# A change to a kernel

A Trainium2 kernel in raw Bass. Each change is traced through the code before it is run; then its result is given, and at the end why.

## The inputs

The reference program's inputs, by name, type and shape:

~~~text
L0_attn_x: float32 [32, 256, 128]
L0_attn_W_in: float32 [128, 512]
L0_attn_W_delta: float32 [256, 256]
L0_attn_b_delta: float32 [256]
L0_attn_W_B: float32 [256, 16]
L0_attn_W_C: float32 [256, 16]
L0_attn_A_log: float32 [256, 16]
L0_attn_D_param: float32 [256]
L0_attn_W_out: float32 [256, 128]
L0_ffn_Wg: float32 [8, 128]
L0_ffn_routing_bias: float32 [8]
L0_ffn_W1: float32 [8, 341, 128]
L0_ffn_W2: float32 [8, 341, 128]
L0_ffn_W3: float32 [8, 128, 341]
L0_ffn_Ws1: float32 [341, 128]
L0_ffn_Ws2: float32 [341, 128]
L0_ffn_Ws3: float32 [128, 341]
~~~

## The kernel

This version passes the check below. Parts that the changes do not touch are left out, as marked.

~~~python
import concourse.bass as bass
from concourse import mybir
from contextlib import ExitStack
F32 = mybir.dt.float32
F32R = mybir.dt.float32r
ALU = mybir.AluOpType
ACT = mybir.ActivationFunctionType
AX = mybir.AxisListType
P = 128
SEQ = 256
TOK = 512
TT = TOK // P
DI = 256
NH = DI // P
NS = 16
GN = 2
NG = NS // GN
NU = NG * NH
E = 8
NX = E + 1
TOPK = 4
HID = 341
NK = 24
HIDDEN = NK * P
EPS = 1e-5
GROUP = 3
GROUP_TILES = 8
GROUPS = NX // GROUP
GROUP_HID = GROUP * HID
def group_pieces():
    pieces = []
    for e in range(GROUP):
        for k in range(HID * e // P, -(-HID * (e + 1) // P)):
            pieces.append((e, k, max(HID * e, P * k), min(HID * (e + 1), P * (k + 1))))
    return pieces
PIECES = group_pieces()
PAIRS = len(PIECES)
NPAIR = GROUPS * PAIRS
TILES = [[(GROUP_TILES * grp + k, PAIRS * grp + n) for n, (of, k, _, _) in enumerate(PIECES) if of == e]
         for grp in range(GROUPS) for e in range(GROUP)]
LAST_EXPERT = [max(e for e in range(NX) if k in dict(TILES[e])) for k in range(NK)]
DA_RING = 8
HB_RING = 4
BB_RING = 4
GATED_RING = 8
S_RING = 3
GATE_STEPS = 12
ABSENT = -3.0e38
CHOSEN = 3.0e38
TABLE_OF = {"soft": "natural_log_exp_and_others", "decay": "natural_log_exp_and_others",
            "gate_exp": "natural_log_exp_and_others", "wi": "silu_and_others", "wi_res": "silu_and_others",
            "silu": "silu_and_others"}
EV_STEPS = 1 + E * TT
W3_STEPS = NX * TT
SP_ORDER = """
c:bbc.3.4.5.6.7 c:load_cur.0 d:b_out.0 m:load_x.0 d:bbc.0.1.2 b:store.0
"""
PE_ORDER = """
b:w3.30 d:turn.0 b:w3.31 d:turn.1.2 b:w3.32 d:turn.3 c:x1T.0 b:w3.33.34.35 d:turn.4 c:h12.0 d:turn.5 c:h12.1
c:gate.0 c:h12.2.3 d:wi_res.0 c:w3.0.1.2.3 d:turn.6.7 c:h12.4.5 d:turn.8 c:h12.6 d:turn.9 c:h12.7 c:w3.4.5.6
d:turn.10 c:h12.8 d:turn.11 c:w3.7 c:h12.9 d:turn.12 c:h12.10 d:turn.13 c:h12.11 d:wi_res.1 c:h12.12 c:w3.8.9.10
d:turn.14.15 c:w3.11 c:h12.13 e:xT.0 d:turn.16 c:h12.14 d:turn.17.18 c:w3.12.13.14.15 e:wi.0 c:h12.15.16
d:turn.19 e:wi.1 d:turn.20 c:h12.17 d:turn.21.22 c:w3.16.17.18 d:turn.23 e:bt.0 c:w3.19 e:dz.0 c:h12.18 e:dz.1
d:turn.24 c:w3.20 d:turn.25 c:w3.21 c:h12.19 c:w3.22 d:turn.26.27 c:w3.23 c:h12.20 d:turn.28.29.30 c:h12.21
d:turn.31 c:h12.22 d:yT.0 c:w3.24 d:yT.1 c:w3.25 e:ct.0 c:w3.26.27 c:h12.23 d:wo.0 c:w3.28.29
"""
ACT_ORDER = """
c:gate_exp.0 d:decay.9 c:silu.3 d:ud.0 c:silu.4.5.6.7 d:ud.1 d:decay.10 d:wi_res.0 c:silu.8.9.10.11.12
d:wi_res.1 d:decay.11.12 c:silu.13.14 e:xT.0 e:wi.0 c:silu.15 e:wi.1 c:silu.16.17 d:decay.13.14.15 e:bt.0 m:xn.0
e:zb.0 c:silu.18 e:zb.1 e:soft.0 c:silu.19.20.21.22 e:decay.0.1.2 c:silu.23 e:decay.3.4.5 e:first.0.1 e:decay.6
d:x1n.0 e:decay.7 d:x1T.0 d:xh.0 d:silu.0.1.2 e:decay.8
"""
DVE_ORDER = """
d:scan.2.3 c:xl.0 d:sum.3.4 b:ev.8 d:sum.5 c:gated.0.1 c:gate.0 c:gated.2 d:scan.4.5 c:gated.3 d:sum.6 c:ev.0
c:gated.4 d:sum.7.8 c:gated.5.6 d:sum.9 c:ginv.0 d:scan.6 c:gated.7 d:scan.7 d:sum.10 c:gated.8 d:sum.11 c:ev.1
c:gated.9 d:sum.12 c:gated.10 d:sum.13 d:scan.8 c:gated.11 d:scan.9 c:gated.12 d:sum.14.15 c:ev.2 d:sum.16
c:gated.13.14 d:sum.17 d:scan.10.11 d:sum.18 c:gated.15 c:ev.3 d:sum.19.20.21.22 c:gated.16.17 d:scan.12
d:sum.23 c:ev.4 d:scan.13.14 d:sum.24.25 c:gated.18 d:scan.15 f:ln.0 d:sum.26.27.28 c:gated.19 d:sum.29
c:gated.20 d:sum.30.31 c:ev.5 d:z.0 c:gated.21 d:z.1 e:c.0 c:ev.6 c:gated.22 e:scan.0.1 d:x1.0 c:gated.23 c:ev.7
e:sum.2
"""
POOL_ORDER = """
c:dbu.11.12.13.14.15 d:delta.0 d:du.0 d:dbu.0.1.2 c:ymul.0 d:dbu.3 c:rstd1.0 d:dbu.4.5.6 c:gem.0 d:dbu.7
m:rstd.0 c:w.0 d:dbu.8.9.10
"""
def orders():
    steps = {}
    for engine, text in (("sp", SP_ORDER), ("pe", PE_ORDER), ("act", ACT_ORDER), ("dve", DVE_ORDER),
                         ("pool", POOL_ORDER)):
        steps[engine] = []
        for entry in text.split():
            part, step = entry.split(":")
            step, *args = step.split(".")
            steps[engine] += [(part, step, int(arg)) for arg in args]
    return steps
def mamba_moe_kernel(nc, x, w_in, w_delta, b_delta, w_b, w_c, a_log, d_param, w_out, wg_t, bias, w1_all,
                     w2_all, w3_all, sel_states, sel_experts, out):
    NT = x.shape[0] * x.shape[1] // TOK
    steps = orders()
    SIDE = ("xT", "wi", "wi_res", "dz", "bt", "ct", "yT", "wo", "x1T", "gate")
    SHIFT = {"f": 1, "m": 0, "e": -1, "d": -2, "c": -3, "b": -4}
    USED = {part for engine in steps for part, _, _ in steps[engine]}
    FIRST = -1
    LAST = NT - 1 - min(SHIFT[part] for part in USED)
    READS = {"xT": "xT", "wi": "wi", "wi_res": "wi_res", "zb": "dz", "bt": "bt", "c": "ct", "z": "yT", "x1": "wo",
             "x1T": "x1T", "gate": "gate"}
    FILLED_IN = {(step, arg): part for part, step, arg in steps["pe"] if step in SIDE}
    LATE = any(FILLED_IN[READS[step], arg] != part for engine in ("act", "dve")
               for part, step, arg in steps[engine] if step in READS)
    LOOP = (1 + LATE - min(SHIFT[part] for part in USED), NT - 1)
    def body_parts(j):
        return "".join(part for part, shift in SHIFT.items() if 0 <= j + shift < NT)
    ALL = body_parts(LOOP[0])
    def side_uses(parts):
        return [(p, s, a) for p, s, a in steps["pe"] if s in SIDE and p in parts]
    def side_before(j, looped=False):
        if looped:
            return side_before(LOOP[0]) - LOOP[0] * len(side_uses(ALL))
        return sum(len(side_uses(body_parts(i))) for i in range(FIRST, j))
    ctx = ExitStack()
    with ctx:
        def sb(name, shape, dt=F32):
            return ctx.enter_context(nc.sbuf_tensor(name, shape, dt))
        def bank(name):
            return ctx.enter_context(nc.psum_tensor(name, [P, 512], F32))
        def sem(name):
            return ctx.enter_context(nc.semaphore(name))
# ... lines 128 to 133 left out
        a_sb = sb("a_sb", [P, NH, NS])
# ... lines 135 to 138 left out
        w1h = sb("w1h", [P, HIDDEN], F32R)
        w1l = sb("w1l", [P, HIDDEN], F32R)
        w2h = sb("w2h", [P, HIDDEN], F32R)
        w2l = sb("w2l", [P, HIDDEN], F32R)
# ... lines 143 to 145 left out
        xn = sb("xn", [P, TT, P])
# ... lines 147 to 149 left out
        soft = sb("soft", [P, NH, TOK])
        delta = sb("delta", [P, NH, TOK])
        y = sb("y", [P, NH, TOK])
        du = sb("du", [P, NH, TOK])
        cbT = sb("cbT", [2 * NS, TOK])
        c_sb = sb("c_sb", [P, TT, NS])
        bbc = sb("bbc", [P, BB_RING, GN * TOK])
        decay = sb("decay", [P, DA_RING, GN, TOK])
        hb = sb("hb", [P, HB_RING, GN, TOK])
        acc = sb("acc", [P, TT, DI])
        one = sb("one", [P, 1])
        stats = {t: sb(f"stats_{t}", [P, TT, 6]) for t in ("x", "x1")}
        mv = {t: sb(f"mv_{t}", [P, TT, 2]) for t in ("x", "x1")}
        veps = {t: sb(f"veps_{t}", [P, TT]) for t in ("x", "x1")}
        negm = {t: sb(f"negm_{t}", [P, TT]) for t in ("x", "x1")}
        rstd = {t: sb(f"rstd_{t}", [P, TT]) for t in ("x", "x1")}
        shift = {t: sb(f"shift_{t}", [P, TT]) for t in ("x", "x1")}
        x1 = sb("x1", [P, TT, P])
        x1n = sb("x1n", [P, TT, P])
        x1nT = sb("x1nT", [P, TOK])
        xh = sb("xh", [P, TOK], F32R)
        xl = sb("xl", [P, TOK], F32R)
# ... lines 172 to 175 left out
        gem = sb("gem", [P, TT, E])
        gsum = sb("gsum", [P, TT])
        ginv = sb("ginv", [P, TT])
        w = sb("w", [P, TT, E])
        s = sb("s", [P, S_RING, TOK])
        gated = sb("gated", [P, GATED_RING, TOK])
        stage = gated[:, :, :].rearrange("p a t -> p (a t)")[:, 0:HIDDEN]
        stage_in = stage.rearrange("p (g c) -> p g c", g=GROUPS)[:, :, 0:GROUP_HID]
        stage_pad = stage.rearrange("p (g c) -> p g c", g=GROUPS)[:, :, GROUP_HID:]
        w3_by_group = w3_sb[:, :, :].rearrange("p (g n) d -> p g n d", g=GROUPS)
        o = sb("o", [P, TT, P])
        b_rows = nc.dram_tensor("b_rows", [NS * TOK], F32, kind="Internal").ap()
        h1_bank = [bank(f"h1_{i}") for i in range(2)]
        h2_bank = [bank(f"h2_{i}") for i in range(2)]
        eo_bank = bank("eo_bank")
        turn_bank = [bank(f"turn_{i}") for i in range(2)]
        side = bank("side")
        consts, blank = sem("consts"), sem("blank")
        small_in = sem("small_in")
        w1_in, w2_in, w3_in = sem("w1_in"), sem("w2_in"), sem("w3_in")
        a_exped, a_ready = sem("a_exped"), sem("a_ready")
        w_hi, w_lo = sem("w_hi"), sem("w_lo")
        x_in_sem, x_cur_sem, out_stored = sem("x_in_sem"), sem("x_cur_sem"), sem("out_stored")
        ln_steps = {"x": sem("ln_steps_x"), "x1": sem("ln_steps_x1")}
        rstd_steps = {"x": sem("rstd_steps_x"), "x1": sem("rstd_steps_x1")}
        xn_ready = {"x": sem("xn_ready_x"), "x1": sem("xn_ready_x1")}
        xnT_ready, wi_ready, sres_ready = sem("xnT_ready"), sem("wi_ready"), sem("sres_ready")
        side_full = sem("side_full")
        zb_ready, soft_steps, delta_ready, du_ready = (
            sem("zb_ready"), sem("soft_steps"), sem("delta_ready"), sem("du_ready"))
        cbT_ready, b_stored, c_ready = sem("cbT_ready"), sem("b_stored"), sem("c_ready")
        bbc_in = [sem(f"bbc_in_{r}") for r in range(BB_RING)]
        dbu_ready, decay_ready, scanned = sem("dbu_ready"), sem("decay_ready"), sem("scanned")
        turned, summed = sem("turned"), sem("summed")
        first_ready = sem("first_ready")
        ud_ready, z_ready, y_ready = sem("ud_ready"), sem("z_ready"), sem("y_ready")
        x1_ready, x1T_ready, xh_ready, xl_ready = sem("x1_ready"), sem("x1T_ready"), sem("xh_ready"), sem("xl_ready")
        gate_steps, gex_ready, gem_ready, ginv_steps, w_ready = (
            sem("gate_steps"), sem("gex_ready"), sem("gem_ready"), sem("ginv_steps"), sem("w_ready"))
        h1_full, h2_full, s_ready, gated_ready = sem("h1_full"), sem("h2_full"), sem("s_ready"), sem("gated_ready")
# ... lines 216 to 218 left out
        def count(turn, per, c):
            j, back = turn
            return per * j + (per * back + c)
        def wait_before(eng, s_, turn, per, c):
            value = count(turn, per, c)
            if isinstance(value, int):
                if value <= 0:
                    return
            else:
                assert per * (LOOP[0] + turn[1]) + c > 0
            eng.wait_ge(s_, value)
        def carry_waits(eng):
            eng.nop(nofuse=True)
        def bodies(eng, program):
            for j in range(FIRST, LOOP[0]):
                program(j, body_parts(j))
            with eng.Fori(*LOOP) as j:
                program(j, ALL)
            for j in range(LOOP[1], LAST + 1):
                program(j, body_parts(j))
        def turn_of(j, part):
            return (j, SHIFT[part])
        def side_index(j, parts, part, step, arg):
            filled = FILLED_IN[step, arg]
            late = SHIFT[filled] - SHIFT[part]
            if isinstance(j, int):
                return side_uses(body_parts(j - late)).index((filled, step, arg)) + 1 + side_before(j - late)
            uses = side_uses(ALL)
            return count((j, -late), len(uses), uses.index((filled, step, arg)) + 1 + side_before(0, True))
        def turned_before(grp):
            return 2 * GN * (grp - HB_RING // NH + 1)
        SMALL = 10
        CONSTS = 7
        FILLS = 2 * NS
        SUMS = 2 * FILLS - 4
        block = ctx.enter_context(nc.Block())
        @block.sync
        def _(sp_eng):
            def load_small():
# ... lines 258 to 265 left out
                for dst, src in small:
                    sp_eng.dma_start(dst, src).then_inc(small_in, 16)
                assert len(small) == SMALL
                sp_eng.wait_ge(blank, 2)
                sp_eng.dma_start(stage_in, w1_all.rearrange("p (g c) -> p g c", g=GROUPS)).then_inc(w1_in, 16)
                w3_of = w3_all.rearrange("(g c) d -> c g d", g=GROUPS)
                for n, (_, k, lo, hi) in enumerate(PIECES):
                    sp_eng.dma_start(w3_by_group[lo - k * P:hi - k * P, :, n, :], w3_of[lo:hi, :, :]).then_inc(w3_in, 16)
            def load_w2():
                sp_eng.wait_ge(w_lo, 1)
                sp_eng.dma_start(stage_in, w2_all.rearrange("p (g c) -> p g c", g=GROUPS)).then_inc(w2_in, 16)
            def program(j, parts):
                for part, step, arg in steps["sp"]:
# ... lines 279 to 300 left out
                    elif step == "bbc":
                        r = arg % BB_RING
                        if arg == 0:
                            sp_eng.wait_ge(b_stored, count(turn, 16, 16))
                            carry_waits(sp_eng)
                        wait_before(sp_eng, dbu_ready, turn, NU, NH * (arg - BB_RING) + NH)
                        carry_waits(sp_eng)
                        sp_eng.dma_start(bbc[:, r, :],
# ... lines 309 to 319 left out
        def _(pool):
            pool.memset(ident[:, :], 0.0).then_inc(consts, 1)
            pool.memset(g[:, :, E:], ABSENT).then_inc(consts, 1)
            pool.memset(needles[:, :, TOPK:], ABSENT).then_inc(consts, 1)
            pool.wait_ge(consts, 1)
            pool.affine_select(out=ident[:, :], in_=ident[:, :], compare_op=ALU.not_equal, fill=1.0, base=0,
                               pattern=[[-1, P]], channel_multiplier=1).then_inc(consts, 1)
            pool.memset(half_exp[:, :], -0.5).then_inc(consts, 1)
            pool.memset(one[:, :], 1.0).then_inc(consts, 1)
            pool.memset(decay[:, :, :, :].rearrange("p r n (b t) -> p (r n b) t", t=SEQ)[:, :, 0:1], 0.0).then_inc(consts, 1)
            pool.memset(stage_pad, 0.0).then_inc(blank, 1)
            pool.memset(w3_sb[:, :, :], 0.0).then_inc(blank, 1)
            pool.wait_ge(small_in, 16 * SMALL)
            def take_rstd(norm, turn):
                pool.wait_ge(ln_steps[norm], count(turn, 2 * TT, 2 * TT))
                wait_before(pool, xn_ready[norm], turn, TT, 0)
# ... lines 336 to 346 left out
            def program(j, parts):
                for part, step, arg in steps["pool"]:
# ... lines 349 to 355 left out
                    elif step == "delta":
                        pool.wait_ge(zb_ready, count(turn, NH, NH))
                        pool.wait_ge(soft_steps, count(turn, 4, 4))
                        pool.tensor_tensor(delta[:, :, :], delta[:, :, :], soft[:, :, :], ALU.add).then_inc(delta_ready, 1)
                    elif step == "du":
                        pool.wait_ge(delta_ready, count(turn, 1, 1))
                        pool.wait_ge(wi_ready, count(turn, NH, NH))
                        wait_before(pool, dbu_ready, turn, NU, 0)
                        pool.tensor_tensor(du[:, :, :], delta[:, :, :], u[:, :, :], ALU.mult).then_inc(du_ready, 1)
                    elif step == "dbu":
                        grp, h = divmod(arg, NH)
                        r = grp % BB_RING
                        pool.wait_ge(du_ready, count(turn, 1, 1))
                        pool.wait_ge(bbc_in[r], count(turn, 16 * NG // BB_RING, 16 * (grp // BB_RING + 1)))
                        wait_before(pool, turned, turn, FILLS, turned_before(grp))
                        pool.tensor_tensor(hb[:, arg % HB_RING, :, :],
                                           du[:, h, :].unsqueeze(1).broadcast_to((P, GN, TOK)),
                                           bbc[:, r, :].rearrange("p (n t) -> p n t", n=GN), ALU.mult).then_inc(dbu_ready, 1)
                    elif step == "ymul":
                        pool.wait_ge(z_ready, count(turn, NH, NH))
                        pool.wait_ge(sres_ready, count(turn, NH, NH))
                        pool.tensor_tensor(y[:, :, :], y[:, :, :], sres[:, :, :], ALU.mult).then_inc(y_ready, 1)
                    elif step == "gem":
                        pool.wait_ge(gex_ready, count(turn, 1, 1))
                        pool.wait_ge(gate_steps, count(turn, GATE_STEPS, GATE_STEPS))
                        wait_before(pool, w_ready, turn, 1, 0)
                        pool.tensor_tensor(gem[:, :, :], gm[:, :, :], mask[:, :, :], ALU.mult).then_inc(gem_ready, 1)
                    elif step == "w":
                        pool.wait_ge(ginv_steps, count(turn, 2, 2))
                        wait_before(pool, ev_done, turn, EV_STEPS, 0)
                        pool.tensor_tensor(w[:, :, :], gem[:, :, :],
                                           ginv[:, :].unsqueeze(2).broadcast_to((P, TT, E)), ALU.mult).then_inc(w_ready, 1)
            bodies(pool, program)
        @block.scalar
        def _(act):
            def read_side(j, parts, part, step, arg, out_ap, in_ap, func, ready):
                act.wait_ge(side_full, side_index(j, parts, part, step, arg))
                act.activation(out_ap, in_ap, func).then_inc(ready, 1)
            def normalize(norm, src, dst, turn):
                act.wait_ge(rstd_steps[norm], count(turn, 4, 4))
                for i in range(TT):
                    act.activation(dst[:, i, :], src[:, i, :], ACT.Identity, bias=shift[norm][:, i:i + 1],
                                   scale=rstd[norm][:, i:i + 1]).then_inc(xn_ready[norm], 1)
            def table_after(parts):
                used = [TABLE_OF[step] for part, step, _ in steps["act"] if part in parts and step in TABLE_OF]
                return used[-1] if used else None
            def program(j, parts):
# ... lines 403 to 405 left out
                for part, step, arg in steps["act"]:
# ... lines 407 to 424 left out
                    elif step == "xh":
                        wait_before(act, h2_full, turn, NK, 0)
                        wait_before(act, xl_ready, turn, 1, 0)
                        act.wait_ge(x1T_ready, count(turn, 1, 1))
                        act.activation(xh[:, :], side[:, :], ACT.Copy).then_inc(xh_ready, 1)
                    elif step == "wi":
                        wait_before(act, du_ready, turn, 1, 0)
# ... lines 432 to 435 left out
                    elif step == "ud":
                        act.wait_ge(wi_ready, count(turn, NH, arg + 1))
                        wait_before(act, x1_ready, turn, 1, 0)
                        act.activation(y[:, arg, :], u[:, arg, :], ACT.Copy, scale=dp_sb[:, arg:arg + 1]).then_inc(ud_ready, 1)
                    elif step == "first":
                        act.wait_ge(turned, count(turn, FILLS, arg + 1))
                        act.wait_ge(c_ready, count(turn, 1, 1))
                        wait_before(act, z_ready, turn, NH, 0)
                        for i in range(2):
                            blk = 2 * arg + i
                            act.activation(acc[:, blk, :], turn_bank[arg][:, i * DI:(i + 1) * DI], ACT.Copy,
                                           scale=c_sb[:, blk, 0:1]).then_inc(first_ready, 1)
                    elif step == "wi_res":
                        wait_before(act, y_ready, turn, 1, 0)
                        read_side(j, parts, part, step, arg, sres[:, arg, :], side[:, :], ACT.Silu, sres_ready)
                    elif step == "bt":
                        wait_before(act, b_stored, turn, 16, 0)
                        wait_before(act, c_ready, turn, 1, 0)
                        read_side(j, parts, part, step, arg, cbT[:, :], side[0:2 * NS, :], ACT.Copy, cbT_ready)
                    elif step == "zb":
                        wait_before(act, delta_ready, turn, 1, 0)
                        wait_before(act, du_ready, turn, 1, 0)
                        wait_before(act, decay_ready, turn, NS * NH, 0)
                        act.wait_ge(side_full, side_index(j, parts, part, "dz", arg))
                        act.activation(soft[:, arg, :], side[:, :], ACT.Abs, bias=bd_sb[:, arg:arg + 1]).then_inc(soft_steps, 1)
                        act.activation(delta[:, arg, :], side[:, :], ACT.Relu, bias=bd_sb[:, arg:arg + 1]).then_inc(zb_ready, 1)
                    elif step == "soft":
                        act.wait_ge(soft_steps, count(turn, 4, 2))
                        act.activation(soft[:, :, :], soft[:, :, :], ACT.Exp, scale=-1.0).then_inc(soft_steps, 1)
                        act.wait_ge(soft_steps, count(turn, 4, 3))
                        act.activation(soft[:, :, :], soft[:, :, :], ACT.Ln, bias=one[:, :]).then_inc(soft_steps, 1)
                    elif step == "decay":
                        grp, h = divmod(arg, NH)
                        act.wait_ge(delta_ready, count(turn, 1, 1))
                        wait_before(act, scanned, turn, NU, arg - DA_RING + 1)
                        for i in range(GN):
                            act.activation(
                                decay[:, arg % DA_RING, i, :].rearrange("p (b t) -> p b t", t=SEQ)[:, :, 1:],
                                delta[:, h, :].rearrange("p (b t) -> p b t", t=SEQ)[:, :, 1:],
                                ACT.Exp, scale=a_sb[:, h, GN * grp + i:GN * grp + i + 1]).then_inc(decay_ready, 1)
                    elif step == "gate_exp":
                        act.wait_ge(gate_steps, count(turn, GATE_STEPS, GATE_STEPS))
                        wait_before(act, gem_ready, turn, 1, 0)
                        act.activation(gm[:, :, :], gm[:, :, :], ACT.Exp).then_inc(gex_ready, 1)
                    elif step == "silu":
                        act.wait_ge(h1_full, count(turn, NK, arg + 1))
                        wait_before(act, gated_ready, turn, NK, arg - S_RING + 1)
                        act.activation(s[:, arg % S_RING, :], h1_bank[arg % 2][:, :], ACT.Silu).then_inc(s_ready, 1)
                    if isinstance(j, int) and j + SHIFT[part] == 0 and (step, arg) in (("zb", 1), ("decay", 9)):
                        cut_hi(step == "decay")
            def cut_hi(second):
                act.wait_ge(w2_in if second else w1_in, 16)
                dst = w2h if second else w1h
                act.activation(dst[:, :], stage, ACT.Copy).then_inc(w_hi, 1)
            act.preload_act_table_set("natural_log_exp_and_others")
            act.wait_ge(small_in, 16 * SMALL)
            act.activation(a_sb[:, :, :], a_sb[:, :, :], ACT.Exp).then_inc(a_exped, 1)
            act.wait_ge(consts, CONSTS)
            act.wait_ge(a_ready, 1)
            bodies(act, program)
        @block.vector
        def _(dve):
            def take_stats(norm, src, turn):
                for i in range(TT):
                    dve.bn_stats(stats[norm][:, i, :], src[:, i, :]).then_inc(ln_steps[norm], 1)
                for i in range(TT):
                    dve.wait_ge(ln_steps[norm], count(turn, 2 * TT, i + 1))
                    carry_waits(dve)
                    dve.bn_aggr(mv[norm][:, i, :], stats[norm][:, i, :]).then_inc(ln_steps[norm], 1)
            def side_wait(j, parts, part, step, arg):
                dve.wait_ge(side_full, side_index(j, parts, part, step, arg))
            def cut_lo(second):
                dve.wait_ge(w_hi, 2 if second else 1)
                hi, lo = (w2h, w2l) if second else (w1h, w1l)
                dve.tensor_tensor(lo[:, :], stage, hi[:, :].bitcast(F32), ALU.subtract).then_inc(w_lo, 1)
            def program(j, parts):
                for part, step, arg in steps["dve"]:
# ... lines 513 to 518 left out
                        take_stats("x", x_in, turn)
                    elif step == "c":
                        wait_before(dve, summed, turn, SUMS, 0)
                        side_wait(j, parts, part, "ct", 0)
                        dve.tensor_copy(c_sb[:, :, :], side[:, 0:TT * NS].rearrange("p (t n) -> p t n", t=TT))\
                           .then_inc(c_ready, 1)
                    elif step == "scan":
                        dve.wait_ge(decay_ready, count(turn, NS * NH, GN * (arg + 1)))
                        dve.wait_ge(dbu_ready, count(turn, NU, arg + 1))
                        states = hb[:, arg % HB_RING, :, :].rearrange("p n t -> p (n t)")
                        dve.tensor_tensor_scan(states,
                                               decay[:, arg % DA_RING, :, :].rearrange("p n t -> p (n t)"),
                                               states, 0.0, ALU.mult, ALU.add).then_inc(scanned, 1)
                    elif step == "sum":
                        n, pair = divmod(arg, 2)
                        dve.wait_ge(turned, count(turn, FILLS, arg + 1))
                        if n == 1:
                            dve.wait_ge(first_ready, count(turn, 4, 2 * pair + 2))
                        else:
# ... lines 538 to 543 left out
                    elif step == "z":
                        dve.wait_ge(ud_ready, count(turn, NH, arg + 1))
                        side_wait(j, parts, part, "yT", arg)
                        dve.tensor_tensor(y[:, arg, :], side[:, :], y[:, arg, :], ALU.add).then_inc(z_ready, 1)
                    elif step == "x1":
                        dve.wait_ge(x_cur_sem, count(turn, 16, 16))
                        wait_before(dve, xn_ready["x1"], turn, TT, 0)
                        wait_before(dve, rstd_steps["x1"], turn, 4, 0)
                        wait_before(dve, ev_done, turn, EV_STEPS, 1 - EV_STEPS)
                        side_wait(j, parts, part, "wo", 0)
                        dve.tensor_tensor(x1[:, :, :], side[:, :].rearrange("p (t d) -> p t d", t=TT), x_cur[:, :, :],
                                          ALU.add).then_inc(x1_ready, 1)
                        dve.wait_ge(x1_ready, count(turn, 1, 1))
                        take_stats("x1", x1, turn)
                    elif step == "xl":
                        dve.wait_ge(xh_ready, count(turn, 1, 1))
                        dve.tensor_tensor(xl[:, :], side[:, :], xh[:, :].bitcast(F32), ALU.subtract).then_inc(xl_ready, 1)
                    elif step == "gate":
                        def then(c, ins):
                            ins.then_inc(gate_steps, 1)
                            dve.wait_ge(gate_steps, count(turn, GATE_STEPS, c))
# ... lines 565 to 567 left out
                        wide_bias = bias_sb[:, :].unsqueeze(1).broadcast_to((P, TT, E))
                        side_wait(j, parts, part, "gate", 0)
                        wait_before(dve, gem_ready, turn, 1, 0)
                        wait_before(dve, gex_ready, turn, 1, 0)
# ... lines 572 to 590 left out
                    elif step == "ginv":
                        dve.wait_ge(gem_ready, count(turn, 1, 1))
                        wait_before(dve, w_ready, turn, 1, 0)
                        carry_waits(dve)
                        dve.tensor_reduce(gsum[:, :], gem[:, :, :], AX.X, ALU.add).then_inc(ginv_steps, 1)
                        dve.wait_ge(ginv_steps, count(turn, 2, 1))
                        dve.reciprocal(ginv[:, :], gsum[:, :]).then_inc(ginv_steps, 1)
                    elif step == "gated":
                        dve.wait_ge(h2_full, count(turn, NK, arg + 1))
                        dve.wait_ge(s_ready, count(turn, NK, arg + 1))
                        old = arg - GATED_RING
                        wait_before(dve, w3_done, turn, W3_STEPS,
                                    TT * (LAST_EXPERT[old % NK] + 1) - (W3_STEPS if old < 0 else 0))
                        dve.tensor_tensor(gated[:, arg % GATED_RING, :], h2_bank[arg % 2][:, :],
                                          s[:, arg % S_RING, :], ALU.mult).then_inc(gated_ready, 1)
                    elif step == "ev":
                        eo = eo_bank[:, :].rearrange("p (t d) -> p t d", t=TT)
                        dve.wait_ge(w3_done, count(turn, W3_STEPS, TT * (arg + 1)))
                        if arg == 0:
                            wait_before(dve, out_stored, turn, 16, 0)
                            dve.tensor_tensor(o[:, :, :], eo, x1[:, :, :], ALU.add).then_inc(ev_done, 1)
                        else:
                            dve.wait_ge(w_ready, count(turn, 1, 1))
                            dve.wait_ge(ev_done, count(turn, EV_STEPS, 1 + TT * (arg - 1)))
                            for i in range(TT):
                                dve.scalar_tensor_tensor(o[:, i, :], eo[:, i, :], w[:, i, arg - 1:arg], o[:, i, :],
                                                         ALU.mult, ALU.add).then_inc(ev_done, 1)
                    if isinstance(j, int) and j + SHIFT[part] == 0 and (step, arg) in (("c", 0), ("scan", 9)):
                        cut_lo(step == "scan")
            dve.wait_ge(a_exped, 1)
            dve.tensor_scalar(a_sb[:, :, :], a_sb[:, :, :], -1.0, None, ALU.mult).then_inc(a_ready, 1)
            dve.wait_ge(consts, CONSTS)
            bodies(dve, program)
        @block.tensor
        def _(pe):
            SIDE_READ = {"xT": (xnT_ready, 1), "wi": (wi_ready, NH), "wi_res": (sres_ready, NH), "dz": (zb_ready, NH),
# ... lines 627 to 647 left out
            def program(j, parts):
                for part, step, arg in steps["pe"]:
# ... lines 650 to 658 left out
                    elif step == "x1T":
                        pe.wait_ge(xn_ready["x1"], count(turn, TT, TT))
                        side_free(j, parts, part, step, arg)
                        for i in range(TT):
# ... lines 663 to 667 left out
                        tile = arg + (NH if step == "wi_res" else 0)
# ... lines 669 to 689 left out
                            mm = pe.transpose(side[:, i * NS:(i + 1) * NS], cbT[0:NS, i * P:(i + 1) * P],
                                              ident[0:NS, 0:NS])
                        mm.then_inc(side_full, 1)
                    elif step == "turn":
                        n, pair = divmod(arg, 2)
                        grp, i_n = divmod(n, GN)
                        pe.wait_ge(scanned, count(turn, NU, NH * (grp + 1)))
                        if n == 1:
                            pe.wait_ge(first_ready, count(turn, 4, 2 * pair + 2))
                        else:
                            wait_before(pe, summed, turn, SUMS, 2 * arg - 6 if n else 2 * pair - 2)
                        for i in range(2):
                            blk = 2 * pair + i
# ... lines 703 to 728 left out
                    elif step == "h12":
                        cols = slice(arg * P, (arg + 1) * P)
                        if arg == 0:
                            pe.wait_ge(xl_ready, count(turn, 1, 1))
                            if isinstance(j, int) and j + SHIFT[part] == 0:
                                pe.wait_ge(w_lo, 2)
                        for banks, hi, lo, free, full in ((h1_bank, w1h, w1l, s_ready, h1_full),
                                                          (h2_bank, w2h, w2l, gated_ready, h2_full)):
                            wait_before(pe, free, turn, NK, arg - 1)
                            dst = banks[arg % 2][:, :]
                            pe.matmul(dst, hi[:, cols], xh[:, :], start=True, stop=False)
                            pe.matmul(dst, hi[:, cols], xl[:, :], start=False, stop=False)
                            pe.matmul(dst, lo[:, cols], xh[:, :], start=False, stop=True).then_inc(full, 1)
                    elif step == "w3":
                        e, blk = divmod(arg, TT)
                        if isinstance(j, int) and j + SHIFT[part] == 0 and arg == 0:
                            pe.wait_ge(w3_in, 16 * PAIRS)
                        if blk == 0:
                            pe.wait_ge(gated_ready, count(turn, NK, TILES[e][-1][0] + 1))
                            wait_before(pe, ev_done, turn, EV_STEPS, 1 + TT * (e - 1) if e else 0)
                        for n, (k, pair) in enumerate(TILES[e]):
                            mm = pe.matmul(eo_bank[:, blk * P:(blk + 1) * P],
                                           gated[:, k % GATED_RING, blk * P:(blk + 1) * P], w3_sb[:, pair, :],
                                           start=(n == 0), stop=(n == len(TILES[e]) - 1))
                        mm.then_inc(w3_done, 1)
            pe.wait_ge(consts, CONSTS)
            pe.wait_ge(small_in, 16 * SMALL)
            bodies(pe, program)
def kernel(**inputs):
# ... lines 758 to 762 left out
    def join(name):
        return np.concatenate([a["L0_ffn_Ws" + name[1]], a["L0_ffn_" + name].reshape(E * HID, P)])
# ... lines 765 to 767 left out
    for part in range(3):
# ... lines 769 to 785 left out
    for name, v in laid.items():
        v = np.ascontiguousarray(v)
        arrays[f"{name}_dram"] = v
        args.append(nc.dram_tensor(f"{name}_dram", v.shape, _mybir.dt.from_np(v.dtype), kind="ExternalInput").ap())
    args.append(nc.dram_tensor("out_dram", laid["x"].shape, _mybir.dt.float32, kind="ExternalOutput").ap())
# ... lines 791 to 794 left out
~~~

## The check

Each version is built for the chip and then run in the instruction-level simulator with its race detector on. The run must end, and the outputs must be finite and agree with the reference within bounds. A version can fail by a data race, a semaphore race, a deadlock, NaN or inf, wrong values, a read of memory that it has not written, or a refusal by the build. The simulator fills memory that was never written with NaN and refuses most reads of bytes that still belong to an earlier tile. The race detector takes semaphore waits and drains, with what follows from them, as order. Queue order serves between TensorE's matmuls and transposes, except in the row-tile case below; on another engine it does not order a compute instruction's write after an earlier compute instruction's read, whatever the distance. It also counts as data races, when nothing orders them, two engines on one PSUM bank and 32-partition quadrant, reads included; two matmuls from different row tiles of one tiling mode into one bank and quadrant; and two Pool instructions in which different Q7 cores both read or both write the same 16 partitions, the cores being counted from each operand's start partition. A wait on an engine's compute instruction covers its earlier compute instructions. Most reads of SBUF or PSUM bytes last written under another tensor's name are refused, padding included.

## Change 1, to the kernel above

~~~diff
--- before.py
+++ after.py
@@ -40,48 +40,49 @@
          for grp in range(GROUPS) for e in range(GROUP)]
 LAST_EXPERT = [max(e for e in range(NX) if k in dict(TILES[e])) for k in range(NK)]
 DA_RING = 8
-HB_RING = 4
+HB_RING = 8
 BB_RING = 4
 GATED_RING = 8
 S_RING = 3
+H_RING = 3
 GATE_STEPS = 12
 ABSENT = -3.0e38
 CHOSEN = 3.0e38
-TABLE_OF = {"soft": "natural_log_exp_and_others", "decay": "natural_log_exp_and_others",
+TABLE_OF = {"soft": "natural_log_exp_and_others", "decay0": "natural_log_exp_and_others",
+            "decay1": "natural_log_exp_and_others",
             "gate_exp": "natural_log_exp_and_others", "wi": "silu_and_others", "wi_res": "silu_and_others",
             "silu": "silu_and_others"}
 EV_STEPS = 1 + E * TT
 W3_STEPS = NX * TT
 SP_ORDER = """
-c:bbc.3.4.5.6.7 c:load_cur.0 d:b_out.0 m:load_x.0 d:bbc.0.1.2 b:store.0
+f:load_x.0 f:load_cur.0 f:b_out.0 f:bbc.0.1.2.3.4.5.6.7 f:store.0
 """
 PE_ORDER = """
-b:w3.30 d:turn.0 b:w3.31 d:turn.1.2 b:w3.32 d:turn.3 c:x1T.0 b:w3.33.34.35 d:turn.4 c:h12.0 d:turn.5 c:h12.1
-c:gate.0 c:h12.2.3 d:wi_res.0 c:w3.0.1.2.3 d:turn.6.7 c:h12.4.5 d:turn.8 c:h12.6 d:turn.9 c:h12.7 c:w3.4.5.6
-d:turn.10 c:h12.8 d:turn.11 c:w3.7 c:h12.9 d:turn.12 c:h12.10 d:turn.13 c:h12.11 d:wi_res.1 c:h12.12 c:w3.8.9.10
-d:turn.14.15 c:w3.11 c:h12.13 e:xT.0 d:turn.16 c:h12.14 d:turn.17.18 c:w3.12.13.14.15 e:wi.0 c:h12.15.16
-d:turn.19 e:wi.1 d:turn.20 c:h12.17 d:turn.21.22 c:w3.16.17.18 d:turn.23 e:bt.0 c:w3.19 e:dz.0 c:h12.18 e:dz.1
-d:turn.24 c:w3.20 d:turn.25 c:w3.21 c:h12.19 c:w3.22 d:turn.26.27 c:w3.23 c:h12.20 d:turn.28.29.30 c:h12.21
-d:turn.31 c:h12.22 d:yT.0 c:w3.24 d:yT.1 c:w3.25 e:ct.0 c:w3.26.27 c:h12.23 d:wo.0 c:w3.28.29
+f:xT.0 f:wi.0 f:wi_res.0 f:wi.1 f:wi_res.1 f:bt.0 f:dz.0.1 f:ct.0
+f:turn.0.1.2.3.4.5.6.7.8.9.10.11.12.13.14.15.16.17.18.19.20.21.22.23.24.25.26.27.28.29.30.31 f:yT.0.1 f:wo.0
+f:x1T.0 f:gate.0 f:h12.0.1.2.3 f:w3.0 f:h12.4 f:w3.1.2 f:h12.5 f:w3.3 f:h12.6 f:w3.4 f:h12.7 f:w3.5.6 f:h12.8
+f:w3.7 f:h12.9.10 f:w3.8.9 f:h12.11 f:w3.10.11 f:h12.12.13 f:w3.12.13 f:h12.14 f:w3.14.15 f:h12.15.16 f:w3.16.17
+f:h12.17 f:w3.18.19 f:h12.18.19 f:w3.20 f:h12.20 f:w3.21.22.23 f:h12.21.22 f:w3.24.25 f:h12.23
+f:w3.26.27.28.29.30.31.32.33.34.35
 """
 ACT_ORDER = """
-c:gate_exp.0 d:decay.9 c:silu.3 d:ud.0 c:silu.4.5.6.7 d:ud.1 d:decay.10 d:wi_res.0 c:silu.8.9.10.11.12
-d:wi_res.1 d:decay.11.12 c:silu.13.14 e:xT.0 e:wi.0 c:silu.15 e:wi.1 c:silu.16.17 d:decay.13.14.15 e:bt.0 m:xn.0
-e:zb.0 c:silu.18 e:zb.1 e:soft.0 c:silu.19.20.21.22 e:decay.0.1.2 c:silu.23 e:decay.3.4.5 e:first.0.1 e:decay.6
-d:x1n.0 e:decay.7 d:x1T.0 d:xh.0 d:silu.0.1.2 e:decay.8
+f:xn.0 f:xT.0 f:wi.0 f:wi_res.0 f:ud.0 f:wi.1 f:wi_res.1 f:ud.1 f:bt.0 f:zb.0.1 f:soft.0 f:decay0.0
+f:decay1.0.1.2.3.4.5.6.7 f:decay0.1 f:decay1.8 f:decay0.2 f:decay1.9 f:first.0.1 f:decay0.3 f:decay1.10
+f:decay0.4 f:decay1.11 f:decay0.5 f:decay1.12 f:decay0.6 f:decay1.13 f:decay0.7 f:decay1.14 f:decay0.8
+f:decay1.15 f:decay0.9.10.11.12.13.14.15 f:x1n.0 f:x1T.0 f:xh.0 f:silu.0 f:gate_exp.0
+f:silu.1.2.3.4.5.6.7.8.9.10.11.12.13.14.15.16.17.18.19.20.21.22.23
 """
 DVE_ORDER = """
-d:scan.2.3 c:xl.0 d:sum.3.4 b:ev.8 d:sum.5 c:gated.0.1 c:gate.0 c:gated.2 d:scan.4.5 c:gated.3 d:sum.6 c:ev.0
-c:gated.4 d:sum.7.8 c:gated.5.6 d:sum.9 c:ginv.0 d:scan.6 c:gated.7 d:scan.7 d:sum.10 c:gated.8 d:sum.11 c:ev.1
-c:gated.9 d:sum.12 c:gated.10 d:sum.13 d:scan.8 c:gated.11 d:scan.9 c:gated.12 d:sum.14.15 c:ev.2 d:sum.16
-c:gated.13.14 d:sum.17 d:scan.10.11 d:sum.18 c:gated.15 c:ev.3 d:sum.19.20.21.22 c:gated.16.17 d:scan.12
-d:sum.23 c:ev.4 d:scan.13.14 d:sum.24.25 c:gated.18 d:scan.15 f:ln.0 d:sum.26.27.28 c:gated.19 d:sum.29
-c:gated.20 d:sum.30.31 c:ev.5 d:z.0 c:gated.21 d:z.1 e:c.0 c:ev.6 c:gated.22 e:scan.0.1 d:x1.0 c:gated.23 c:ev.7
-e:sum.2
+f:ln.0 f:c.0 f:scan0.0 f:scan1.0 f:scan0.1 f:scan1.1 f:scan0.2 f:scan1.2 f:sum.2.3 f:scan0.3 f:scan1.3 f:sum.4
+f:scan0.4 f:scan1.4 f:sum.5.6.7 f:scan0.5 f:scan1.5 f:sum.8 f:scan0.6 f:scan1.6 f:sum.9.10.11 f:scan0.7
+f:scan1.7 f:sum.12 f:scan0.8 f:scan1.8 f:sum.13.14.15 f:scan0.9 f:scan1.9 f:sum.16 f:scan0.10 f:scan1.10
+f:sum.17.18.19 f:scan0.11 f:scan1.11 f:sum.20 f:scan0.12 f:scan1.12 f:sum.21.22.23 f:scan0.13 f:scan1.13
+f:sum.24 f:scan0.14 f:scan1.14 f:sum.25.26.27 f:scan0.15 f:scan1.15 f:sum.28.29.30.31 f:z.0.1 f:x1.0 f:xl.0
+f:gate.0 f:gated.0 f:ginv.0 f:gated.1.2.3.4.5 f:ev.0 f:gated.6.7.8 f:ev.1 f:gated.9.10.11 f:ev.2
+f:gated.12.13.14 f:ev.3 f:gated.15.16.17 f:ev.4 f:gated.18.19.20 f:ev.5 f:gated.21.22.23 f:ev.6.7.8
 """
 POOL_ORDER = """
-c:dbu.11.12.13.14.15 d:delta.0 d:du.0 d:dbu.0.1.2 c:ymul.0 d:dbu.3 c:rstd1.0 d:dbu.4.5.6 c:gem.0 d:dbu.7
-m:rstd.0 c:w.0 d:dbu.8.9.10
+f:rstd.0 f:delta.0 f:du.0 f:dbu.0.1.2.3.4.5.6.7.8.9.10.11.12.13.14.15 f:ymul.0 f:rstd1.0 f:gem.0 f:w.0
 """
 def orders():
     steps = {}
@@ -154,7 +155,7 @@
         cbT = sb("cbT", [2 * NS, TOK])
         c_sb = sb("c_sb", [P, TT, NS])
         bbc = sb("bbc", [P, BB_RING, GN * TOK])
-        decay = sb("decay", [P, DA_RING, GN, TOK])
+        decay = sb("decay", [P, DA_RING, TOK])
         hb = sb("hb", [P, HB_RING, GN, TOK])
         acc = sb("acc", [P, TT, DI])
         one = sb("one", [P, 1])
@@ -185,8 +186,8 @@
         w3_by_group = w3_sb[:, :, :].rearrange("p (g n) d -> p g n d", g=GROUPS)
         o = sb("o", [P, TT, P])
         b_rows = nc.dram_tensor("b_rows", [NS * TOK], F32, kind="Internal").ap()
-        h1_bank = [bank(f"h1_{i}") for i in range(2)]
-        h2_bank = [bank(f"h2_{i}") for i in range(2)]
+        h_bank = [bank(f"h_{i}") for i in range(H_RING)]
+        decay_bank = bank("decay_bank")
         eo_bank = bank("eo_bank")
         turn_bank = [bank(f"turn_{i}") for i in range(2)]
         side = bank("side")
@@ -205,7 +206,9 @@
             sem("zb_ready"), sem("soft_steps"), sem("delta_ready"), sem("du_ready"))
         cbT_ready, b_stored, c_ready = sem("cbT_ready"), sem("b_stored"), sem("c_ready")
         bbc_in = [sem(f"bbc_in_{r}") for r in range(BB_RING)]
-        dbu_ready, decay_ready, scanned = sem("dbu_ready"), sem("decay_ready"), sem("scanned")
+        dbu_ready = sem("dbu_ready")
+        decay_ready = [sem(f"decay_ready_{i}") for i in range(GN)]
+        scanned = [sem(f"scanned_{i}") for i in range(GN)]
         turned, summed = sem("turned"), sem("summed")
         first_ready = sem("first_ready")
         ud_ready, z_ready, y_ready = sem("ud_ready"), sem("z_ready"), sem("y_ready")
@@ -248,7 +251,7 @@
         def turned_before(grp):
             return 2 * GN * (grp - HB_RING // NH + 1)
         SMALL = 10
-        CONSTS = 7
+        CONSTS = 8
         FILLS = 2 * NS
         SUMS = 2 * FILLS - 4
         block = ctx.enter_context(nc.Block())
@@ -326,7 +329,7 @@
                                pattern=[[-1, P]], channel_multiplier=1).then_inc(consts, 1)
             pool.memset(half_exp[:, :], -0.5).then_inc(consts, 1)
             pool.memset(one[:, :], 1.0).then_inc(consts, 1)
-            pool.memset(decay[:, :, :, :].rearrange("p r n (b t) -> p (r n b) t", t=SEQ)[:, :, 0:1], 0.0).then_inc(consts, 1)
+            pool.memset(decay[:, :, :].rearrange("p r (b t) -> p (r b) t", t=SEQ)[:, :, 0:1], 0.0).then_inc(consts, 1)
             pool.memset(stage_pad, 0.0).then_inc(blank, 1)
             pool.memset(w3_sb[:, :, :], 0.0).then_inc(blank, 1)
             pool.wait_ge(small_in, 16 * SMALL)
@@ -455,7 +458,8 @@
                     elif step == "zb":
                         wait_before(act, delta_ready, turn, 1, 0)
                         wait_before(act, du_ready, turn, 1, 0)
-                        wait_before(act, decay_ready, turn, NS * NH, 0)
+                        for i in range(GN):
+                            wait_before(act, decay_ready[i], turn, NU, 0)
                         act.wait_ge(side_full, side_index(j, parts, part, "dz", arg))
                         act.activation(soft[:, arg, :], side[:, :], ACT.Abs, bias=bd_sb[:, arg:arg + 1]).then_inc(soft_steps, 1)
                         act.activation(delta[:, arg, :], side[:, :], ACT.Relu, bias=bd_sb[:, arg:arg + 1]).then_inc(zb_ready, 1)
@@ -464,15 +468,15 @@
                         act.activation(soft[:, :, :], soft[:, :, :], ACT.Exp, scale=-1.0).then_inc(soft_steps, 1)
                         act.wait_ge(soft_steps, count(turn, 4, 3))
                         act.activation(soft[:, :, :], soft[:, :, :], ACT.Ln, bias=one[:, :]).then_inc(soft_steps, 1)
-                    elif step == "decay":
+                    elif step in ("decay0", "decay1"):
+                        i = int(step[-1])
                         grp, h = divmod(arg, NH)
                         act.wait_ge(delta_ready, count(turn, 1, 1))
-                        wait_before(act, scanned, turn, NU, arg - DA_RING + 1)
-                        for i in range(GN):
-                            act.activation(
-                                decay[:, arg % DA_RING, i, :].rearrange("p (b t) -> p b t", t=SEQ)[:, :, 1:],
-                                delta[:, h, :].rearrange("p (b t) -> p b t", t=SEQ)[:, :, 1:],
-                                ACT.Exp, scale=a_sb[:, h, GN * grp + i:GN * grp + i + 1]).then_inc(decay_ready, 1)
+                        wait_before(act, scanned[i], turn, NU, arg if i == 0 else arg - DA_RING + 1)
+                        dst = decay_bank[:, :] if i == 0 else decay[:, arg % DA_RING, :]
+                        act.activation(dst.rearrange("p (b t) -> p b t", t=SEQ)[:, :, 1:],
+                                       delta[:, h, :].rearrange("p (b t) -> p b t", t=SEQ)[:, :, 1:],
+                                       ACT.Exp, scale=a_sb[:, h, GN * grp + i:GN * grp + i + 1]).then_inc(decay_ready[i], 1)
                     elif step == "gate_exp":
                         act.wait_ge(gate_steps, count(turn, GATE_STEPS, GATE_STEPS))
                         wait_before(act, gem_ready, turn, 1, 0)
@@ -480,9 +484,9 @@
                     elif step == "silu":
                         act.wait_ge(h1_full, count(turn, NK, arg + 1))
                         wait_before(act, gated_ready, turn, NK, arg - S_RING + 1)
-                        act.activation(s[:, arg % S_RING, :], h1_bank[arg % 2][:, :], ACT.Silu).then_inc(s_ready, 1)
-                    if isinstance(j, int) and j + SHIFT[part] == 0 and (step, arg) in (("zb", 1), ("decay", 9)):
-                        cut_hi(step == "decay")
+                        act.activation(s[:, arg % S_RING, :], h_bank[2 * arg % H_RING][:, :], ACT.Silu).then_inc(s_ready, 1)
+                    if isinstance(j, int) and j + SHIFT[part] == 0 and (step, arg) in (("zb", 1), ("decay1", 9)):
+                        cut_hi(step == "decay1")
             def cut_hi(second):
                 act.wait_ge(w2_in if second else w1_in, 16)
                 dst = w2h if second else w1h
@@ -522,13 +526,13 @@
                         side_wait(j, parts, part, "ct", 0)
                         dve.tensor_copy(c_sb[:, :, :], side[:, 0:TT * NS].rearrange("p (t n) -> p t n", t=TT))\
                            .then_inc(c_ready, 1)
-                    elif step == "scan":
-                        dve.wait_ge(decay_ready, count(turn, NS * NH, GN * (arg + 1)))
+                    elif step in ("scan0", "scan1"):
+                        i = int(step[-1])
+                        dve.wait_ge(decay_ready[i], count(turn, NU, arg + 1))
                         dve.wait_ge(dbu_ready, count(turn, NU, arg + 1))
-                        states = hb[:, arg % HB_RING, :, :].rearrange("p n t -> p (n t)")
-                        dve.tensor_tensor_scan(states,
-                                               decay[:, arg % DA_RING, :, :].rearrange("p n t -> p (n t)"),
-                                               states, 0.0, ALU.mult, ALU.add).then_inc(scanned, 1)
+                        states = hb[:, arg % HB_RING, i, :]
+                        dve.tensor_tensor_scan(states, decay_bank[:, :] if i == 0 else decay[:, arg % DA_RING, :],
+                                               states, 0.0, ALU.mult, ALU.add).then_inc(scanned[i], 1)
                     elif step == "sum":
                         n, pair = divmod(arg, 2)
                         dve.wait_ge(turned, count(turn, FILLS, arg + 1))
@@ -601,7 +605,7 @@
                         old = arg - GATED_RING
                         wait_before(dve, w3_done, turn, W3_STEPS,
                                     TT * (LAST_EXPERT[old % NK] + 1) - (W3_STEPS if old < 0 else 0))
-                        dve.tensor_tensor(gated[:, arg % GATED_RING, :], h2_bank[arg % 2][:, :],
+                        dve.tensor_tensor(gated[:, arg % GATED_RING, :], h_bank[(2 * arg + 1) % H_RING][:, :],
                                           s[:, arg % S_RING, :], ALU.mult).then_inc(gated_ready, 1)
                     elif step == "ev":
                         eo = eo_bank[:, :].rearrange("p (t d) -> p t d", t=TT)
@@ -615,8 +619,9 @@
                             for i in range(TT):
                                 dve.scalar_tensor_tensor(o[:, i, :], eo[:, i, :], w[:, i, arg - 1:arg], o[:, i, :],
                                                          ALU.mult, ALU.add).then_inc(ev_done, 1)
-                    if isinstance(j, int) and j + SHIFT[part] == 0 and (step, arg) in (("c", 0), ("scan", 9)):
-                        cut_lo(step == "scan")
+                    if isinstance(j, int) and j + SHIFT[part] == 0 and (step, arg) in (("c", 0), ("scan1", 9)):
+                        cut_lo(step == "scan1")
+            dve.memset(decay_bank[:, :].rearrange("p (b t) -> p b t", t=SEQ)[:, :, 0:1], 0.0).then_inc(consts, 1)
             dve.wait_ge(a_exped, 1)
             dve.tensor_scalar(a_sb[:, :, :], a_sb[:, :, :], -1.0, None, ALU.mult).then_inc(a_ready, 1)
             dve.wait_ge(consts, CONSTS)
@@ -693,7 +698,7 @@
                     elif step == "turn":
                         n, pair = divmod(arg, 2)
                         grp, i_n = divmod(n, GN)
-                        pe.wait_ge(scanned, count(turn, NU, NH * (grp + 1)))
+                        pe.wait_ge(scanned[i_n], count(turn, NU, NH * (grp + 1)))
                         if n == 1:
                             pe.wait_ge(first_ready, count(turn, 4, 2 * pair + 2))
                         else:
@@ -732,10 +737,12 @@
                             pe.wait_ge(xl_ready, count(turn, 1, 1))
                             if isinstance(j, int) and j + SHIFT[part] == 0:
                                 pe.wait_ge(w_lo, 2)
-                        for banks, hi, lo, free, full in ((h1_bank, w1h, w1l, s_ready, h1_full),
-                                                          (h2_bank, w2h, w2l, gated_ready, h2_full)):
-                            wait_before(pe, free, turn, NK, arg - 1)
-                            dst = banks[arg % 2][:, :]
+                        for half, hi, lo, full in ((0, w1h, w1l, h1_full), (1, w2h, w2l, h2_full)):
+                            if half:
+                                wait_before(pe, s_ready, turn, NK, arg)
+                            else:
+                                wait_before(pe, gated_ready, turn, NK, arg - 1)
+                            dst = h_bank[(2 * arg + half) % H_RING][:, :]
                             pe.matmul(dst, hi[:, cols], xh[:, :], start=True, stop=False)
                             pe.matmul(dst, hi[:, cols], xl[:, :], start=False, stop=False)
                             pe.matmul(dst, lo[:, cols], xh[:, :], start=False, stop=True).then_inc(full, 1)
~~~

### Trace

**Step 1. Inventory of the hunks, in order.**
- Constants: `HB_RING` 4→8, new `H_RING = 3`, and `TABLE_OF` keys `decay0` and `decay1`.
- Orders: every step is now in part `f`. Decay and scan are each split in two.
- `decay` becomes `[P, 8, TOK]`.
- PSUM: `h_bank` of 3 plus `decay_bank` replace four h banks.
- `decay_ready` and `scanned` become lists of two.
- `CONSTS` 7→8, and Pool's memset of `decay` is reshaped.
- ACT: the `zb` waits, `decay0/1`, the `silu` source, and the hook for `cut_hi`.
- DVE: `scan0/1`, the `gated` source, the hook for `cut_lo`, and a new `memset` of `decay_bank` that increments `consts`.
- PE: the `turn` wait, and the `h12` banks and waits.

**Step 2. Do the loop bounds survive one part?** `USED = {"f"}` and `SHIFT["f"]` is 1, so `FIRST = -1` and `LAST = NT-2`. `LATE` is False, so `LOOP = (0, NT-1)`. Body -1 is item 0, the loop gives items 1 to NT-1, and the tail range is empty. For the loop, `side_before(0, True)` is one body's side uses, so the index continues correctly. The assertion `per * (0 + 1) + c > 0` holds: among its cases are `16 - 7`, `32 - 12`, `60 - 2` and `33 + 1 - 33`.

**Step 3. Space.** `decay` falls from 32 to 16 KiB per partition and `hb` grows from 16 to 32, for a net of zero. PSUM has 3 + 1 + 1 + 2 + 1 = 8 banks, which is all of them.

**Step 4. hb ring of 8.** `dbu.8` (grp 4) waits for `turned >= 2*2*(4-4+1) = 4`, which is all four turns of group 0. Those read slots 0 and 1. `dbu.15` (grp 7) waits for 16, groups 0 to 3. Item 1's `dbu.0` waits for 32 - 12 = 20, so group 4 is done, the last user of slots 0 and 1. Each turn waited on `scanned[i_n]`, so both scans of the slot are covered.

**Step 5. decay_bank, one slot.** `decay0.arg` waits for `scanned[0] >= 16*item + arg`. `scan0.arg` waits for `decay_ready[0] >= 16*item + arg + 1`. For arg 0, 1 and 15 the two engines strictly alternate, and across items `decay0.0` waits for 16*item. No collision on the bank arises. The scan has one PSUM input and one SBUF input, and the Trainium skill's PSUM page allows VectorE one tensor input from PSUM. ACT's fp32 write is legal. Columns 0 and 256 are zeroed by the DVE memset, and ACT and DVE both wait for `CONSTS` = 8 before the bodies.

**Step 6. decay ring for i = 1.** `decay1.8` waits for `scanned[1] >= 1`, so slot 0 is free. `decay1.15` waits for 8. Next item's `decay1.0` waits for 16 - 7 = 9, which is scan1.8, the last user of slot 0. This closes.

**Step 7. h ring of 3.** Write q = 2*arg + half. The earlier user of the bank is q - 3.
- Half 0: this is h2 of arg-2, read by `gated`, and the wait is `gated_ready >= arg - 1`.
- Half 1: this is h1 of arg-1, read by `silu`, and the wait is `s_ready >= arg`.
- Example arg 5: h1 takes bank 1, last held by q = 7 (h2 of 3), and the wait is for 4. Correct.
- The item boundary: 48 is a multiple of 3, and arg 0 of item 1 waits for gated 23, h2 of 22 (q = 45, bank 0). Correct.

**Step 8. Can the mamba order hang?** ACT does `decay0.0`, `decay1.0` to `.7`, `decay0.1` (needs scan0.0), `decay1.8` (needs scan1.0), `decay0.2`, `decay1.9`, then `first`. DVE runs scans to arg 2 from these, then `sum.2.3` waits for turns 2 and 3. These need `first_ready` and `scanned[1] >= 2`, both reachable. `turn.4` needs scan0.3 and `summed` 2. `sum.8` needs turn.8 and scan0.5, already issued. `bbc.4` needs `dbu_ready >= 2`. In item 0 `cut_hi(True)` follows `decay1.9`, which does not depend on `cut_lo(True)` after scan1.9. The placement of `load_w2` is left out.

**Step 9. Can the MoE order hang?** Experts need 3, 6, 8, 11, 14, 16, 19, 22 and 24 gated tiles.
- `w3.3` comes after h12.5; DVE does gated.5, then ev.0, which `w3.4` needs.
- `h12.10` needs 9 gated, and gated.8 precedes ev.1, so `w3.8` can follow.
- `h12.19` needs 18, and gated.17 precedes ev.4.
- `h12.20` needs 19, and gated.18 needs `w3_done >= 20`, met by `w3.19`.
- `h12.23` needs 22, and gated.21 needs `w3_done >= 24`, met by `w3.23`.

There is no cycle.

**Step 10. The count of `consts`.** Pool increments it for `ident`, `g`, `needles`, `affine_select`, `half_exp`, `one` and `decay`, seven in all. The DVE memset makes eight, so waits for `CONSTS` need every increment and are sound.

**Step 11. Is every wait on `consts` a wait for the total?** No. Pool has `pool.memset(ident[:, :], 0.0).then_inc(consts, 1)`, two more memsets, then `pool.wait_ge(consts, 1)`, then `affine_select` reading and rewriting `ident`. Before the change only Pool's own increments could raise `consts`, so a value of 1 meant that the first Pool memset had completed.

Now `dve.memset(decay_bank...).then_inc(consts, 1)` is DVE's first instruction and waits on nothing. It writes two elements per partition, while `ident` takes 128. Its increment can bring `consts` to 1 while `ident` is still being filled. Does any line order it after the Pool memset? The line `dve.wait_ge(a_exped, 1)` comes after it, not before. So the threshold 1 can be met by either engine's increment.

**Step 12. Would Pool's own order rescue it?** The skill's GPSIMD page says that consecutive Pool instructions are not a barrier between cores. Here each core handles its own partitions, so the bytes might come out right. The wait itself still has two possible unordered sources. A missing order on `ident` is a consequence of the same fault.

**Step 13. Weighing.** Rings, banks, counts and engine order close in steps 2 to 9. What remains is in the preamble and exists on every schedule: an intermediate threshold on a semaphore now raised by two unordered engines. The forecast is a report of a semaphore race at Pool's `wait_ge(consts, 1)`, with the data race on `ident` as the less likely name for the same fault.

Verdict before the run: it fails with a semaphore race (chance of passing: 12 in 100).

### Result

The version failed with a semaphore race.

~~~text
SemaphoreRace: Pool (I-214) waits for semaphore $100 consts >= 1, which can be met by Pool (I-208) (incremented it to 1) and also by Pool (I-208) (incremented it to 1), Pool (I-209) (incremented it to 2), Pool (I-210) (incremented it to 4): on hardware the wait may pass after either.
~~~

## Trying a fix

Step 11 found it: I-214 is Pool's `pool.wait_ge(consts, 1)`, and the value 3 missing between I-209's 2 and I-210's 4 is the unordered DVE increment. That increment has to follow those the wait counts; waiting for Pool's seven keeps `CONSTS` at 8.

~~~diff
--- before.py
+++ after.py
@@ -622,4 +622,5 @@
                     if isinstance(j, int) and j + SHIFT[part] == 0 and (step, arg) in (("c", 0), ("scan1", 9)):
                         cut_lo(step == "scan1")
+            dve.wait_ge(consts, CONSTS - 1)
             dve.memset(decay_bank[:, :].rearrange("p (b t) -> p b t", t=SEQ)[:, :, 0:1], 0.0).then_inc(consts, 1)
             dve.wait_ge(a_exped, 1)
~~~

The wait for 7 counts all of Pool's increments and none of DVE's, so DVE's increment is always the eighth and lies after the one that Pool's wait for 1 counts. Pool reaches 7 without needing DVE, so no cycle forms, and every wait for 8 still covers both memsets. The remaining risk is a fault hidden so far in the new orders, likely at the left-out placement of `load_w2` or in left-out waits. Chance of passing: 84 in 100.

The patched version passed the check.

The race on `consts` is gone, and the simulator reported no other fault behind it; the patched version was not run on a chip. The patch cures the fault but orders more than needed: a DVE wait for 1 would do. It gives up the overlap of DVE's memset and its `a_sb` scaling with Pool's constants. A separate semaphore for `decay_bank` would also serve. Naming `load_w2` was a guess at left-out lines.

## Why change 1 failed

The deciding rule is that an increment which a wait does not count, but which can help to meet it in place of one that it counts, is safe only when it is ordered after that wait, or after the increments that the wait counted. The check lists a semaphore race as a failure. Before the change Pool alone raised `consts`, so its own later increments followed the counted one.

On a chip the early pass is real, but harm is unclear. Both `ident` instructions start at partition 0, so each Q7 core rereads only its own partitions. The skill's GPSIMD page describes stale reads of partitions that a different core wrote, and here no core reads those.

The trace in hindsight. The forecast was right, and by the true cause. Step 11 decided it. The counts that the case rests on hold: seven Pool increments plus one, the ring waits of 4, 16, 20 and 9, eight banks, and the expert needs of 3 to 24. Step 12 rightly left the bytes of `ident` open, and the runs do not settle them. Step 8 rested partly on the left-out `load_w2` placement. The failing run does not settle the deadlock doubts of steps 8 and 9, but the patched version, with the same orders, passed in the simulator.

To carry over. When an instruction on another engine is made to increment an existing semaphore, check every wait on it below the total as well as the final count, because an unordered increment can meet the lower threshold.
